# A change to a kernel

A Trainium2 kernel in raw Bass. Each change is traced through the code before it is run; then its result is given, and at the end why.

## The inputs

From the reference program:

~~~python
kernel_name = 'mk_adj_ffn_d2_adj_r2_7a9acd'
~~~

The reference program's inputs, by name, type and shape:

~~~text
x: float32 [64, 128, 128]
adj: float32 [64, 128, 128]
nodemask: float32 [64, 128]
L0_gnn_weight: float32 [128, 128]
L0_gnn_bias: float32 [128]
L0_ffn_router_w: float32 [8, 128]
L0_ffn_w1: float32 [8, 128, 128]
L0_ffn_b1: float32 [8, 128]
L0_ffn_w2: float32 [8, 128, 128]
L0_ffn_b2: float32 [8, 128]
L1_gnn_W: float32 [128, 128]
L1_gnn_b: float32 [128]
L1_gnn_a1: float32 [128]
L1_gnn_a2: float32 [128]
L1_gnn_att_b: float32 []
L1_ffn_Wr: float32 [128, 8]
L1_ffn_br: float32 [8]
L1_ffn_W1: float32 [8, 128, 256]
L1_ffn_b1: float32 [8, 256]
L1_ffn_W2: float32 [8, 256, 128]
L1_ffn_b2: float32 [8, 128]
L1_ffn_gamma: float32 [128]
L1_ffn_beta: float32 [128]
~~~

## The kernel

This version passes the check below. Parts that the changes do not touch are left out, as marked.

~~~python
import concourse.bass as bass
from concourse import mybir
from contextlib import ExitStack
fp32 = mybir.dt.float32
fp16 = mybir.dt.float16
int32 = mybir.dt.int32
ALU = mybir.AluOpType
ACT = mybir.ActivationFunctionType
AX = mybir.AxisListType
class Count:
    def __init__(self, sem, free=0):
        self.sem, self.free = sem, free
    def wait(self, eng, n):
        eng.wait_ge(self.sem, n + self.free)
class Chain:
    def __init__(self, eng, sem, base=0):
        self.eng, self.sem, self.base, self.n = eng, sem, base, 0
    def __call__(self, ins):
        self.n += 1
        ins.then_inc(self.sem, 1)
        self.eng.wait_ge(self.sem, self.base + self.n)
def graph_network(nc, x, adj, nodemask, g0_w, g0_b, f0_router, f0_w1, f0_b1, f0_w2, f0_b2,
                  g1_w, g1_b, g1_a1, g1_a2, g1_attb, f1_wr, f1_br, f1_w1, f1_b1, f1_w2, f1_b2,
                  gamma, beta, out):
    B, N, D = x.shape
    E = f0_router.shape[0]
    F = f1_w1.shape[2]
    HALVES = F // D
    T = 4
    GW = T * N
    G = B // T
    CAPACITY = float(-(-B * N * 5 // (4 * E)))
    EPS = 1e-5
    WS = 64.0
    BIG = -3.0e38
    ctx = ExitStack()
    with ctx:
        def sb(name, shape, dt=fp32):
            return ctx.enter_context(nc.sbuf_tensor(name, shape, dt))
        credits = []
        def count(name, free=0):
            c = Count(ctx.enter_context(nc.semaphore(name)), free)
            if free:
                credits.append(c)
            return c
        def sem(name):
            return ctx.enter_context(nc.semaphore(name))
        X = sb("X", [128, B * D])
# ... lines 49 to 52 left out
        XN = sb("XN", [128, 2, GW])
        ZT = sb("ZT", [128, 2, GW])
# ... lines 55 to 60 left out
        ident = sb("ident", [128, 128])
        ident16 = sb("ident16", [128, 128], fp16)
        ones = sb("ones", [128, 128])
        selector = sb("selector", [128, E, 128], fp16)
        rank = sb("rank", [128, E])
        two_ones = sb("two_ones", [128, 128], fp16)
        rows_in = sb("rows_in", [128, 128])
        cols = sb("cols", [128, 128])
        g0w = sb("g0w", [128, D])
        g0b = sb("g0b", [128, D])
        g1w = sb("g1w", [128, D])
        g1b = sb("g1b", [128, D])
        avec = sb("avec", [128, 4])
        attb = sb("attb", [128, 1])
        wr = sb("wr", [128, E])
        br = sb("br", [B, E])
        gam = sb("gam", [128, D])
        bet = sb("bet", [128, D])
        epst = sb("epst", [128, 1])
        router_h = sb("router_h", [128, E], fp16)
        router_l = sb("router_l", [128, E], fp16)
        raw = sb("raw", [128, 2 * E * D + 2 * E * F])
        w1raw = raw[:, 0:E * D]
        w2raw = raw[:, E * D:2 * E * D]
        m1raw = raw[:, 2 * E * D:2 * E * D + E * F]
        m2raw = raw[:, 2 * E * D + E * F:]
        w1h, w1l = sb("w1h", [128, E * D], fp16), sb("w1l", [128, E * D], fp16)
        w2h, w2l = sb("w2h", [128, E * D], fp16), sb("w2l", [128, E * D], fp16)
        m1h, m1l = sb("m1h", [128, E * F], fp16), sb("m1l", [128, E * F], fp16)
        b2raw = sb("b2raw", [128, D])
        b2w = sb("b2w", [128, D], fp16)
        b2t = sb("b2t", [128, D], fp16)
        mb1raw = XTl[:, :].bitcast(fp32)[0:64, E * D:E * D + E * F]
        mb1 = sb("mb1", [128, E * F], fp16)
        mb2 = sb("mb2", [E, D])
        mbt = XTh[0:64, 0:E * F]
        wTh, wTl = sb("wTh", [128, D], fp16), sb("wTl", [128, D], fp16)
        v12 = sb("v12", [128, 2])
        v1h, v1l = sb("v1h", [128, 128], fp16), sb("v1l", [128, 128], fp16)
        v2h, v2l = sb("v2h", [128, 128], fp16), sb("v2l", [128, 128], fp16)
        att_const = sb("att_const", [128, 1])
        lg = [ZT[:, 0, :], sb("gates", [128, B * E]), ZT[:, 1, :], adj_in[:, 3, :]]
        small = [sb(f"small{i}", [128, B]) for i in range(3)]
        cpad = sb("cpad", [128, 2, T, 128], fp16)
        cT = sb("cT", [128, 2, GW], fp16)
        h32 = adj_in
        hc32 = ZT
        hh = sb("hh", [128, 4, GW], fp16)
        hl = sb("hl", [128, 4, GW], fp16)
        def in_raw(k, n=2):
            return raw[:, k * GW:(k + n) * GW].rearrange("p (a c) -> p a c", a=n)
        sig, att, H = in_raw(0), in_raw(2), in_raw(4)
        U = in_raw(6)
        frac = sb("frac", [128, 2, 3 * T])
        xsum = sb("xsum", [128, B])
        r = [sb(f"r{i}", [B, E]) for i in range(6)]
        rc = [sb(f"rc{i}", [B, 1]) for i in range(8)]
        diag = sb("diag", [B, 4, B])
        gate = sb("gate", [128, 4, B])
        index = sb("index", [128, 2 * B], int32)
        mix = sb("mix", [B, 2, E])
        mixT = sb("mixT", [E, 2, B])
        b2sum = sb("b2sum", [128, D], fp16)
        b2high = sb("b2high", [128, D], fp16)
        pick = sb("pick", [128, B], fp16)
        hT = sb("hT", [128, 4, 2 * F])
        PS = ctx.enter_context(nc.psum_tensor("PS", [128, 8, 512], fp32))
        def bank(i):
            return PS[:, i, :]
        def tile(t, b, n=1, w=128):
            return t[:, bass.ds(b * w, n * w)]
        vec = sem("vec_own")
        scl = sem("act_own")
        pool = sem("pool_own")
        weights_loaded = sem("weights_loaded")
        big_loaded = sem("big_loaded")
        mid_high = sem("mid_high")
        late_high = sem("late_high")
        late_low = sem("late_low")
        ident_made = sem("ident_made")
        prep_pe = sem("prep_pe")
        prep_hi = sem("prep_hi")
# ... lines 143 to 165 left out
        logits_made = sem("logits_made")
# ... lines 167 to 194 left out
        n4_act = count("n4_act")
        n4_dve = count("n4_dve")
        n4_turned = count("n4_turned", 2)
        n4_kept = count("n4_kept", 2)
        n4h_saved = count("n4h_saved")
        n4l_saved = count("n4l_saved", 2)
        route_pe = sem("route_pe")
        route_dve = sem("route_dve")
# ... lines 203 to 219 left out
        CG = 4
        CB = CG * T
        CHUNKS = B // CB
        block = ctx.enter_context(nc.Block())
        @block.sync
        def _(sp):
# ... lines 226 to 231 left out
            with sp.Fori(0, G // 4) as it:
                for q in range(4):
                    g = it * 4 + q
                    adj_turned.wait(sp, it * 4 + (q - 3))
                    sp.dma_start(adj_in[:, q, :].rearrange("p (t d) -> p t d", t=T),
                                 adj[bass.ds(g * T, T), :, :].rearrange("t p d -> p t d")).then_inc(group_loaded[q], 16)
            for dst, src in (
                    (w1raw.rearrange("p (e f) -> p e f", e=E), f0_w1.rearrange("e d f -> d e f")),
# ... lines 240 to 252 left out
        SMALL, BIG_LOADS = 16 * (15 + 1 + 3 + 2), 16 * 4
        @block.gpsimd
        def _(g_):
# ... lines 256 to 270 left out
            def add_row(g, row):
                return g_.tensor_tensor(tile(X, g, 1, GW).rearrange("p (t d) -> p t d", t=T),
                                        tile(X, g, 1, GW).rearrange("p (t d) -> p t d", t=T),
                                        row[:, :].unsqueeze(1).broadcast_to([128, T, D]), ALU.add)
# ... lines 275 to 281 left out
            with g_.Fori(0, G // 2) as it:
                for p in range(2):
                    g = it * 2 + p
                    n2_act.wait(g_, g + 1)
                    n2_dve.wait(g_, g + 1)
                    g_.tensor_tensor(tile(X, g, 1, GW), tile(X, g, 1, GW), XN[:, p, :], ALU.add).then_inc(n2_added.sem, 1)
            with g_.Fori(0, G * E // 8) as it:
                for k in range(8):
# ... lines 290 to 294 left out
            def attend(g, p):
                sig_ready.wait(g_, g + 1)
                att_used.wait(g_, g - 1)
                g_.tensor_tensor(att[:, p, :], sig[:, p, :], tile(adjT, g, 1, GW), ALU.mult).then_inc(att_ready.sem, 1)
            def residual(g, p):
                u_saved.wait(g_, g + 1)
                g_.tensor_tensor(tile(X, g, 1, GW), U[:, p, :], tile(X, g, 1, GW), ALU.add).then_inc(x3_ready.sem, 1)
            g_.wait_ge(adj_masked, G)
            attend(0, 0)
# ... lines 304 to 310 left out
            with g_.Fori(0, G // 2) as it:
                for p in range(2):
                    g = it * 2 + p
                    n4_act.wait(g_, g + 1)
                    n4_dve.wait(g_, g + 1)
                    add_row(g, bet).then_inc(xb_ready.sem, 1)
            def fetch(g, p):
                n4l_saved.wait(g_, g + 1)
                f_made.wait(g_, (g - 1) * T)
                for dst, src in ((hh, XTh), (hl, XTl)):
                    ins = g_.tensor_copy(dst[:, p, :], tile(src, g, 1, GW))
                ins.then_inc(x_fetched.sem, 1)
# ... lines 323 to 326 left out
        def _(act):
            own = Chain(act, scl)
            def load(dst, src):
                act.dma_start(dst, src).then_inc(weights_loaded, 16)
# ... lines 331 to 350 left out
            def sqrt(k):
                act.wait_ge(moments, k)
                act.activation(ln_a[:, :], ln_c[:, :], ACT.Sqrt, bias=epst[:, :]).then_inc(sqrt_done, 1)
            def norm(dst, g, ready, rows=range(T)):
                for j in rows:
                    ins = act.activation(dst[:, j * D:(j + 1) * D], X[:, bass.ds(g * GW + j * D, D)], ACT.Identity,
                                         bias=nmr[:, bass.ds(g * T + j, 1)], scale=rstd[:, bass.ds(g * T + j, 1)])
                ins.then_inc(ready.sem, 1)
            act.wait_ge(weights_loaded, SMALL)
            act.wait_ge(ident_made, 1)
            own(act.activation(ident16[:, :], ident[:, :], ACT.Copy))
            act.wait_ge(prep_pe, 1)
            own(act.activation(cols[:, 0:B + 2 * E], bank(6)[:, 0:B + 2 * E], ACT.Copy))
            own(act.activation(wTh[:, :], bank(6)[:, 128:256], ACT.Copy, scale=WS))
            own(act.activation(v12[:, :], bank(6)[:, 256:258], ACT.Copy, scale=WS))
            own(act.activation(v1h[:, :], v12[:, 0:1].broadcast_to([128, 128]), ACT.Copy))
            own(act.activation(v2h[:, :], v12[:, 1:2].broadcast_to([128, 128]), ACT.Copy))
            own(act.activation(router_h[:, :], cols[:, B:B + E], ACT.Copy, scale=WS))
            own(act.activation(att_const[:, :], bank(6)[:, 258:259], ACT.Identity, bias=attb[:, :]))
            act.sem_inc(prep_hi, 1)
            sqrt(1)
            act.wait_ge(ln_ready, 1)
            def save_adj(g, q):
                adj_turned.wait(act, g + 1)
                act.activation(tile(adjT, g, 1, GW), bank(q % 2), ACT.Copy).then_inc(adjT_saved.sem, 1)
            def save_z(g, p):
                z_made.wait(act, g + 1)
                o_made.wait(act, g - 1)
                act.activation(ZT[:, p, :], bank(2 + p), ACT.Copy).then_inc(z_saved.sem, 1)
            def n1_norm(g, p):
                z_made.wait(act, g - 1)
                norm(XN[:, p, :], g, xn_act, (0, 1, 2))
            def g0_step(g, q):
                if not (isinstance(g, int) and g + 2 >= G):
                    n1_norm(g + 2, q % 2)
                    save_adj(g + 2, q + 2)
                if not (isinstance(g, int) and g + 1 >= G):
                    save_z(g + 1, (q + 1) % 2)
# ... lines 389 to 410 left out
            def n2_norm(g, p):
                n2_turned.wait(act, g - 1)
                n2_added.wait(act, g - 1)
                norm(XN[:, p, :], g, n2_act, (0, 1))
            def n2_high(g, p):
                n2_turned.wait(act, g + 1)
                act.activation(tile(XTh, g, 1, GW), bank(p), ACT.Copy).then_inc(n2h_saved.sem, 1)
            n2_norm(0, 0)
            with act.Fori(0, G // 2 - 1) as it:
# ... lines 420 to 427 left out
            def gelu(n, k):
                up_made.wait(act, n + 1)
                hc_ready.wait(act, n - 1)
                act.activation(h32[:, k % 2, :], bank(k % 2), ACT.Gelu, bias=cols[:, B + E + k % E:B + E + k % E + 1],
                               scale=1.0 / WS).then_inc(gelu_done.sem, 1)
            def high(n, k):
                hc_ready.wait(act, n + 1)
                down_made.wait(act, n - 3)
                act.activation(hh[:, k % 4, :], hc32[:, k % 2, :], ACT.Copy).then_inc(hh_ready.sem, 1)
            gelu(0, 0)
            for k in range(E):
# ... lines 439 to 452 left out
            def n3_norm(g, p):
                n3_turned.wait(act, g - 1)
                norm(XN[:, p, :], g, n3_ready)
            def n3_high(g, p):
                n3_turned.wait(act, g + 1)
                act.activation(hh[:, p, :], bank(0), ACT.Copy).then_inc(n3h_saved.sem, 1)
            def sigmoid(g, p):
                scores_made.wait(act, g + 1)
                att_ready.wait(act, g - 1)
                act.activation(sig[:, p, :], bank(1 + p), ACT.Sigmoid, bias=att_const[:, 0:1],
                               scale=1.0 / WS).then_inc(sig_ready.sem, 1)
            n3_norm(0, 0)
            n3_norm(1, 1)
# ... lines 466 to 474 left out
                    sigmoid(g + 1, 1 - p)
                    n3_norm(g + 4, p)
            n3_high(G - 2, 0)
            sigmoid(G - 3, 1)
            n3_high(G - 1, 1)
            sigmoid(G - 2, 0)
            sigmoid(G - 1, 1)
            sqrt(4)
            act.wait_ge(ln_ready, 4)
            def n4_norm(g, p):
                n4_turned.wait(act, g - 1)
                n4_kept.wait(act, g - 1)
                norm(XN[:, p, :], g, n4_act, (0, 1))
            def n4_high(g, p):
                n4_turned.wait(act, g + 1)
                act.activation(tile(XTh, g, 1, GW), bank(6 + p), ACT.Copy).then_inc(n4h_saved.sem, 1)
            n4_norm(0, 0)
            with act.Fori(0, G // 2 - 1) as it:
                for p in range(2):
                    n4_norm(it * 2 + (p + 1), 1 - p)
                    n4_high(it * 2 + p, p)
            n4_norm(G - 1, 1)
            n4_high(G - 2, 0)
            n4_high(G - 1, 1)
            act.wait_ge(route_dve, 2)
            act.activation(r[1][:, :], r[1][:, :], ACT.Exp).then_inc(route_act, 1)
            act.wait_ge(route_dve, 4)
            act.activation(r[1][:, :], r[1][:, :], ACT.Exp).then_inc(route_act, 1)
            act.wait_ge(route_dve, 5)
            act.activation(rc[5][:, :], rc[5][:, :], ACT.Exp).then_inc(route_act, 1)
            def gelu2(b, k):
                f_made.wait(act, b + 1)
                h_turned.wait(act, b - 3)
                act.activation(h32[:, k % 4, :], bank(k % 2), ACT.Gelu, scale=1.0 / WS).then_inc(g_ready.sem, 1)
            def gated(b, k):
                h_turned.wait(act, b + 1)
                y_made.wait(act, b - 3)
                act.activation(hT[:, k % 4, F:2 * F], bank(3 + k % 2 * 2)[:, 0:F], ACT.Copy,
                               scale=gate[:, 1, bass.ds(b, 1)]).then_inc(hT_act.sem, 1)
            def z_norm(b):
                z = tile(adjT, b)
                act.activation(z, z, ACT.Identity, bias=nmr[:, bass.ds(b, 1)],
                               scale=rstd[:, bass.ds(b, 1)]).then_inc(norm_ready.sem, 1)
            def z_root(c):
                act.wait_ge(z_moments, c + 1)
                at = bass.ds(c * CB, CB)
                act.activation(ln_a[:, at], ln_c[:, at], ACT.Sqrt, bias=epst[:, :]).then_inc(z_sqrt, 1)
            def chunk(c, first=False, last=False):
                for i in range(CG):
                    for k in range(T):
# ... lines 525 to 550 left out
        def _(dve):
            own = Chain(dve, vec)
            def low(dst, src, high_part):
                own(dve.scalar_tensor_tensor(dst, src, WS, high_part, ALU.mult, ALU.subtract))
            def finish_stats(k):
                me, qe, mo, qo = (stats[:, :, i] for i in (1, 2, 4, 5))
                own(dve.tensor_tensor(ln_b[:, :], me, mo, ALU.subtract))
                own(dve.tensor_tensor(ln_c[:, :], qe, qo, ALU.add))
                own(dve.scalar_tensor_tensor(ln_b[:, :], ln_b[:, :], 0.25, ln_b[:, :], ALU.mult, ALU.mult))
                own(dve.scalar_tensor_tensor(ln_c[:, :], ln_c[:, :], 1.0 / D, ln_b[:, :], ALU.mult, ALU.add))
                dve.sem_inc(moments, 1)
                own(dve.tensor_tensor(ln_b[:, :], me, mo, ALU.add))
                dve.wait_ge(sqrt_done, k)
                own(dve.reciprocal(rstd[:, :], ln_a[:, :]))
                own(dve.scalar_tensor_tensor(nmr[:, :], ln_b[:, :], -0.5, rstd[:, :], ALU.mult, ALU.mult))
                dve.sem_inc(ln_ready, 1)
            def group_stats(g, rows=range(T)):
                for j in rows:
                    ins = dve.bn_stats(stats[:, bass.ds(g * T + j, 1), :], tile(X, g * T + j))
                return ins
# ... lines 571 to 579 left out
            finish_stats(1)
            def norm(g, p, ready, rows=(2, 3)):
                for j in rows:
                    ins = dve.tensor_scalar(XN[:, p, j * D:(j + 1) * D], X[:, bass.ds(g * GW + j * D, D)],
                                            rstd[:, bass.ds(g * T + j, 1)], nmr[:, bass.ds(g * T + j, 1)],
                                            ALU.mult, ALU.add)
                ins.then_inc(ready.sem, 1)
            def n1_norm(g, p):
                z_made.wait(dve, g - 1)
                norm(g, p, xn_dve, (3,))
            def n1_add(g, p):
                o_made.wait(dve, g + 1)
                bias_added.wait(dve, g + 1)
                dve.tensor_tensor(tile(X, g, 1, GW), bank(4 + p), tile(X, g, 1, GW), ALU.add).then_inc(x1_saved.sem, 1)
            def n1_stats(g):
                x1_saved.wait(dve, g + 1)
                group_stats(g).then_inc(own_stats, 1)
            n1_norm(0, 0)
            n1_norm(1, 1)
            dve.wait_ge(prep_hi, 1)
            low(router_l[:, :], cols[:, B:B + E], router_h[:, :])
            low(wTl[:, :], bank(6)[:, 128:256], wTh[:, :])
            own(dve.tensor_tensor(v1l[:, :], v12[:, 0:1].broadcast_to([128, 128]), v1h[:, :], ALU.subtract))
            own(dve.tensor_tensor(v2l[:, :], v12[:, 1:2].broadcast_to([128, 128]), v2h[:, :], ALU.subtract))
            own(dve.tensor_copy(selector[:, :, :], ident[:, 0:E].unsqueeze(2).broadcast_to([128, E, 128])))
            own(dve.tensor_tensor(selector[:, :, :], selector[:, :, :],
                                  ident[:, 32:32 + E].unsqueeze(2).broadcast_to([128, E, 128]), ALU.add))
            own(dve.tensor_tensor(pick[:, :], ident[:, 0:B], ident[:, B:2 * B], ALU.add))
            own(dve.tensor_scalar(pick[:, :], pick[:, :], 1.0 / WS, None, ALU.mult))
            dve.sem_inc(prep_done, 1)
            n1_norm(2, 0)
            n1_add(0, 0)
            n1_norm(3, 1)
# ... lines 613 to 628 left out
            def n2_norm(g, p):
                n2_turned.wait(dve, g - 1)
                n2_added.wait(dve, g - 1)
                norm(g, p, n2_dve)
            def n2_low(g, p):
                n2h_saved.wait(dve, g + 1)
                dve.tensor_tensor(tile(XTl, g, 1, GW), bank(p), tile(XTh, g, 1, GW),
                                  ALU.subtract).then_inc(n2l_saved.sem, 1)
            n2_norm(0, 0)
            dve.wait_ge(mid_high, 1)
            low(w1l[:, :], w1raw, w1h[:, :])
            low(w2l[:, :], w2raw, w2h[:, :])
            low(b2w[64:64 + E, :], b2raw[64:64 + E, :], b2t[64:64 + E, :])
            dve.sem_inc(prep_done, 1)
            with dve.Fori(0, G // 2 - 1) as it:
                for p in range(2):
                    n2_norm(it * 2 + (p + 1), 1 - p)
                    n2_low(it * 2 + p, p)
            n2_norm(G - 1, 1)
            n2_low(G - 2, 0)
            n2_low(G - 1, 1)
            dve.wait_ge(logits_made, 1)
            def v3(t):
                return t.rearrange("p (b e) -> p b e", e=E)
            def wide(t):
                return t[:, :].unsqueeze(2).broadcast_to([128, B, E])
            L, O, K, M = lg[0], lg[1][:, :], lg[2], lg[3]
            m1, m2, kk = small
            rank3 = rank[:, :].unsqueeze(1).broadcast_to([128, B, E])
            own(dve.tensor_scalar(L, bank(7), 1.0 / WS, None, ALU.mult))
            own(dve.tensor_reduce(m1[:, :], v3(L), AX.X, ALU.max))
            own(dve.tensor_tensor(v3(M), v3(L), wide(m1), ALU.subtract))
            dve.sem_inc(exp_in, 1)
            own(dve.tensor_tensor(v3(K), v3(L), wide(m1), ALU.is_equal))
            own(dve.tensor_tensor(v3(K), v3(K), rank3, ALU.mult))
            own(dve.tensor_reduce(kk[:, :], v3(K), AX.X, ALU.max))
            own(dve.tensor_tensor(v3(O), v3(K), wide(kk), ALU.is_equal))
            own(dve.scalar_tensor_tensor(L, O, BIG, L, ALU.mult, ALU.add))
            own(dve.tensor_reduce(m2[:, :], v3(L), AX.X, ALU.max))
            own(dve.tensor_tensor(v3(K), v3(L), wide(m2), ALU.is_equal))
            own(dve.tensor_tensor(v3(K), v3(K), rank3, ALU.mult))
            own(dve.tensor_reduce(kk[:, :], v3(K), AX.X, ALU.max))
            own(dve.tensor_tensor(v3(K), v3(K), wide(kk), ALU.is_equal))
            own(dve.tensor_tensor(O, O, K, ALU.add))
            dve.wait_ge(exp_out, 1)
            own(dve.tensor_tensor(O, O, M, ALU.mult))
            own(dve.tensor_reduce(m1[:, :], v3(O), AX.X, ALU.add))
            own(dve.reciprocal(m1[:, :], m1[:, :]))
            own(dve.tensor_tensor(v3(O), v3(O), wide(m1), ALU.mult))
            def gates(g, p):
                c_turned.wait(dve, g - 1)
                src = O[:, bass.ds(g * T * E, T * E)].rearrange("p (t e) -> p t e", e=E)
                own_g(dve.tensor_scalar(cpad[:, p, :, 0:E], src, 1.0, None, ALU.mult))
                own_g(dve.tensor_scalar(cpad[:, p, :, 64:64 + E], src, 1.0, None, ALU.mult))
                dve.tensor_tensor(cpad[:, p, :, 32:32 + E], src, cpad[:, p, :, 0:E],
                                  ALU.subtract).then_inc(cpad_ready.sem, 1)
            def gates_copy(g, p):
                c_turned.wait(dve, g + 1)
                if not (isinstance(g, int) and g < 2):
                    down_made.wait(dve, g * E - E)
                dve.tensor_copy(cT[:, p, :], bank(6).bitcast(fp16)[:, 0:GW]).then_inc(c_saved.sem, 1)
            def gate_hidden(n, k):
                gelu_done.wait(dve, n + 1)
                cb_made.wait(dve, n + 1)
                hl_ready.wait(dve, n - 1)
                dve.tensor_tensor(hc32[:, k % 2, :], bank(2 + k % 2), h32[:, k % 2, :],
                                  ALU.mult).then_inc(hc_ready.sem, 1)
            def mask_adj(g):
                dve.tensor_tensor(tile(adjT, g, 1, GW).rearrange("p (t d) -> p t d", t=T),
                                  tile(adjT, g, 1, GW).rearrange("p (t d) -> p t d", t=T),
                                  cols[:, bass.ds(g * T, T)].unsqueeze(2).broadcast_to([128, T, D]),
                                  ALU.mult).then_inc(adj_masked, 1)
            def ffn_add(g, p):
                moe_made.wait(dve, g + 1)
                dve.scalar_tensor_tensor(tile(X, g, 1, GW), bank(4 + p), 1.0 / WS, tile(X, g, 1, GW),
                                         ALU.mult, ALU.add).then_inc(x2_saved.sem, 1)
            def ffn_stats(g, rows):
                x2_saved.wait(dve, g + 1)
                ins = group_stats(g, rows)
                if T - 1 in rows:
                    ins.then_inc(own_stats, 1)
            def extras(g, k, p):
                if k == 1:
                    mask_adj(g)
                elif k == 4:
                    ffn_add(g - 1, p)
                elif k in (5, 6):
                    ffn_stats(g - 1, range(k * 2 - 10, k * 2 - 8))
# ... lines 717 to 750 left out
            def n3_low(g, p):
                n3h_saved.wait(dve, g + 1)
                dve.tensor_tensor(hl[:, p, :], bank(0), hh[:, p, :], ALU.subtract).then_inc(n3l_saved.sem, 1)
            def project(g, p):
                proj_made.wait(dve, g + 1)
                att_used.wait(dve, g - 1)
                dve.scalar_tensor_tensor(H[:, p, :].rearrange("p (t d) -> p t d", t=T),
                                         bank(3 + p).rearrange("p (t d) -> p t d", t=T), 1.0 / WS,
                                         g1b[:, :].unsqueeze(1).broadcast_to([128, T, D]),
                                         ALU.mult, ALU.add).then_inc(h_saved.sem, 1)
            def attended(g, p, chain):
                att_used.wait(dve, g + 1)
# ... lines 763 to 774 left out
            def x3_stats(g):
                x3_ready.wait(dve, g + 1)
                group_stats(g).then_inc(own_stats, 1)
            LINKS3 = 5
            def g1_step(g, q, base):
                if 1 <= base <= G:
                    attended(g - 1, (q - 1) % 2, Chain(dve, frac_own, (g - 1) * LINKS3))
                if base + 2 < G:
                    n3_low(g + 2, q % 2)
                if base >= 2:
                    x3_stats(g - 2)
                if base + 1 < G:
                    project(g + 1, (q + 1) % 2)
# ... lines 788 to 791 left out
            g1_step(1, 1, 1)
            with dve.Fori(1, G // 2 - 1) as it:
                for p in range(2):
                    g1_step(it * 2 + p, p, 2)
            for g in range(G - 2, G + 2):
                g1_step(g, g % 2, g)
            done_stats += G
            dve.wait_ge(own_stats, done_stats)
            finish_stats(4)
            def n4_norm(g, p):
                n4_turned.wait(dve, g - 1)
                n4_kept.wait(dve, g - 1)
                norm(g, p, n4_dve)
            def n4_low(g, p):
                n4_act.wait(dve, g + 1)
                n4_dve.wait(dve, g + 1)
                dve.tensor_scalar(tile(adjT, g, 1, GW), XN[:, p, :], 1.0, None, ALU.mult).then_inc(n4_kept.sem, 1)
                n4h_saved.wait(dve, g + 1)
                dve.tensor_tensor(tile(XTl, g, 1, GW), bank(6 + p), tile(XTh, g, 1, GW),
                                  ALU.subtract).then_inc(n4l_saved.sem, 1)
            n4_norm(0, 0)
            with dve.Fori(0, G // 2 - 1) as it:
                for p in range(2):
                    n4_norm(it * 2 + (p + 1), 1 - p)
                    n4_low(it * 2 + p, p)
            n4_norm(G - 1, 1)
            n4_low(G - 2, 0)
            n4_low(G - 1, 1)
            dve.wait_ge(route_pe, 1)
            own(dve.tensor_copy(xsum[:, :], bank(5)[:, 0:B]))
            dve.sem_inc(route_dve, 1)
            dve.wait_ge(route_pe, 2)
            def row(t, n=E):
                return t[:, 0:1].broadcast_to([B, n])
            own(dve.scalar_tensor_tensor(r[0][:, :], bank(2)[0:B, 0:E], 1.0 / N, br[:, :], ALU.mult, ALU.add))
            own(dve.tensor_reduce(rc[0][:, :], r[0][:, :], AX.X, ALU.max))
            own(dve.tensor_tensor(r[1][:, :], r[0][:, :], row(rc[0]), ALU.subtract))
            dve.sem_inc(route_dve, 1)
            dve.wait_ge(route_act, 1)
            own(dve.tensor_reduce(rc[1][:, :], r[1][:, :], AX.X, ALU.add))
            own(dve.reciprocal(rc[1][:, :], rc[1][:, :]))
            own(dve.tensor_tensor(r[2][:, :], r[1][:, :], row(rc[1]), ALU.mult))
            dve.sem_inc(route_dve, 1)
            dve.wait_ge(route_pe, 3)
            own(dve.tensor_scalar(r[3][:, :], bank(3)[0:B, 0:E], float(N), CAPACITY, ALU.mult, ALU.max))
            own(dve.reciprocal(r[4][:, :], r[3][:, :]))
            own(dve.tensor_scalar(r[4][:, :], r[4][:, :], CAPACITY, None, ALU.mult))
            own(dve.tensor_scalar(r[3][:, :], r[3][:, :], CAPACITY, None, ALU.is_gt))
            own(dve.tensor_scalar(r[4][:, :], r[4][:, :], -1.0, None, ALU.add))
            own(dve.tensor_tensor(r[4][:, :], r[4][:, :], r[3][:, :], ALU.mult))
            own(dve.tensor_scalar(r[4][:, :], r[4][:, :], 1.0, None, ALU.add))
            own(dve.tensor_tensor(r[0][:, :], r[2][:, :], r[4][:, :], ALU.mult))
            own(dve.tensor_reduce(rc[0][:, :], r[0][:, :], AX.X, ALU.max))
            own(dve.tensor_tensor(r[1][:, :], r[0][:, :], row(rc[0]), ALU.subtract))
            dve.sem_inc(route_dve, 1)
            dve.wait_ge(route_act, 2)
            own(dve.tensor_reduce(rc[1][:, :], r[1][:, :], AX.X, ALU.add))
            own(dve.reciprocal(rc[1][:, :], rc[1][:, :]))
            own(dve.tensor_tensor(r[0][:, :], r[1][:, :], row(rc[1]), ALU.mult))
            for i, (m, k) in enumerate(((rc[0], rc[2]), (rc[1], rc[3]))):
                own(dve.tensor_reduce(m[:, :], r[0][:, :], AX.X, ALU.max))
                own(dve.tensor_tensor(r[2][:, :], r[0][:, :], row(m), ALU.is_equal))
                own(dve.tensor_tensor(r[2][:, :], r[2][:, :], rank[0:B, :], ALU.mult))
                own(dve.tensor_reduce(k[:, :], r[2][:, :], AX.X, ALU.max))
                if i == 0:
                    own(dve.tensor_tensor(r[2][:, :], r[2][:, :], row(k), ALU.is_equal))
                    own(dve.scalar_tensor_tensor(r[0][:, :], r[2][:, :], BIG, r[0][:, :], ALU.mult, ALU.add))
            own(dve.tensor_tensor(rc[5][:, :], rc[1][:, :], rc[0][:, :], ALU.subtract))
            dve.sem_inc(route_dve, 1)
            dve.wait_ge(route_act, 3)
            own(dve.tensor_scalar(rc[6][:, :], rc[5][:, :], 1.0, None, ALU.add))
            own(dve.reciprocal(rc[6][:, :], rc[6][:, :]))
            own(dve.tensor_tensor(rc[7][:, :], rc[5][:, :], rc[6][:, :], ALU.mult))
            for i, (c, w) in enumerate(((rc[2], rc[6]), (rc[3], rc[7]))):
                own(dve.tensor_scalar(mix[:, i, :], rank[0:B, :], c[:, 0:1], w[:, 0:1], ALU.is_equal, ALU.mult))
            own(dve.tensor_tensor(mix[:, 0, :], mix[:, 0, :], mix[:, 1, :], ALU.add))
            for c in (rc[2], rc[3]):
                own(dve.tensor_scalar(c[:, :], c[:, :], -float(F), float(E * F), ALU.mult, ALU.add))
            for i, c in enumerate((rc[6], rc[7], rc[2], rc[3])):
                own(dve.tensor_scalar(diag[:, i, :], ident[0:B, 0:B], c[:, 0:1], None, ALU.mult))
            dve.sem_inc(route_dve, 1)
            dve.wait_ge(route_pe, 4)
            own(dve.tensor_copy(gate[:, :, :], bank(2)[:, 0:4 * B].rearrange("p (i b) -> p i b", i=4)))
            own(dve.tensor_copy(index[:, :].rearrange("p (b k) -> p k b", k=2), gate[:, 2:4, :]))
            dve.sem_inc(route_ready, 1)
            own(dve.tensor_copy(mixT[:, :, :], bank(6)[0:E, 0:B].unsqueeze(1).broadcast_to([E, 2, B])))
            dve.sem_inc(route_dve, 1)
            dve.wait_ge(route_pe, 5)
            own(dve.tensor_scalar(b2high[:, :], bank(7)[:, 0:D], WS, None, ALU.mult))
            own(dve.tensor_copy(b2sum[0:B, :], b2high[0:B, :]))
            low(b2sum[B:2 * B, :], bank(7)[B:2 * B, 0:D], b2high[B:2 * B, :])
            dve.sem_inc(route_ready, 1)
            z_own = sem("z_own")
            out_own = sem("out_own")
            chunk_own = sem("chunk_own")
            def gated(b, k):
                h_turned.wait(dve, b + 1)
                y_made.wait(dve, b - 3)
                dve.tensor_scalar(hT[:, k % 4, 0:F], bank(2 + k % 2 * 2)[:, 0:F], gate[:, 0, bass.ds(b, 1)], None,
                                  ALU.mult).then_inc(hT_dve.sem, 1)
            def z_sum(b, k):
                y_made.wait(dve, b + 1)
                dve.tensor_tensor(tile(adjT, b), bank(6 + k % 2)[:, 0:D], tile(adjT, b), ALU.add).then_inc(y_saved.sem, 1)
            def z_stats(b):
                y_saved.wait(dve, b + 1)
                dve.bn_stats(stats[:, bass.ds(b, 1), :], tile(adjT, b)).then_inc(z_own, 1)
            def z_begin(c, link):
                at = bass.ds(c * CB, CB)
                me, qe, mo, qo = (stats[:, at, i] for i in (1, 2, 4, 5))
                dve.wait_ge(z_own, c * CB + CB)
                link(dve.tensor_tensor(ln_b[:, at], me, mo, ALU.subtract))
                link(dve.tensor_tensor(ln_c[:, at], qe, qo, ALU.add))
                link(dve.scalar_tensor_tensor(ln_b[:, at], ln_b[:, at], 0.25, ln_b[:, at], ALU.mult, ALU.mult))
                link(dve.scalar_tensor_tensor(ln_c[:, at], ln_c[:, at], 1.0 / D, ln_b[:, at], ALU.mult, ALU.add))
                dve.sem_inc(z_moments, 1)
                link(dve.tensor_tensor(ln_b[:, at], me, mo, ALU.add))
            def z_end(c, link):
                at = bass.ds(c * CB, CB)
                dve.wait_ge(z_sqrt, c + 1)
                link(dve.reciprocal(rstd[:, at], ln_a[:, at]))
                link(dve.scalar_tensor_tensor(nmr[:, at], ln_b[:, at], -0.5, rstd[:, at], ALU.mult, ALU.mult))
                dve.sem_inc(z_ln, 1)
            def finish_group(g):
                norm_ready.wait(dve, g * T + T)
                dve.tensor_tensor(tile(adjT, g, 1, GW).rearrange("p (t d) -> p t d", t=T),
                                  tile(adjT, g, 1, GW).rearrange("p (t d) -> p t d", t=T),
                                  gam[:, :].unsqueeze(1).broadcast_to([128, T, D]), ALU.mult).then_inc(out_own, 1)
                xb_ready.wait(dve, g + 1)
                dve.wait_ge(out_own, g + 1)
                dve.tensor_tensor(tile(X, g, 1, GW), tile(adjT, g, 1, GW), tile(X, g, 1, GW),
                                  ALU.add).then_inc(out_ready.sem, 1)
            LINKS = 7
            def chunk(c, first=False, last=False):
                for i in range(CG):
                    for k in range(T):
# ... lines 927 to 950 left out
        def _(pe):
            def product(dst, parts, **kw):
                for i, (a, c) in enumerate(parts):
                    ins = pe.matmul(dst, a, c, start=(i == 0), stop=(i == len(parts) - 1))
                return ins
            def turn_adj(g, loads, q):
                pe.wait_ge(group_loaded[q], loads * 16)
                adjT_saved.wait(pe, g - 1)
                for j in range(T):
                    ins = pe.transpose(bank(q % 2)[:, j * N:(j + 1) * N], adj_in[:, q, j * N:(j + 1) * N], ident[:, :])
                ins.then_inc(adj_turned.sem, 1)
            def prepare():
                pe.wait_ge(weights_loaded, SMALL)
                pe.wait_ge(ident_made, 1)
                pe.transpose(bank(6)[:, 0:B + 2 * E], rows_in[0:B + 2 * E, :], ident[0:B + 2 * E, 0:B + 2 * E])
                pe.transpose(bank(6)[:, 128:256], g1w[:, :], ident[:, :])
                pe.matmul(bank(6)[:, 256:258], g1w[:, :], avec[:, 0:2], start=True, stop=True)
                b_wide = avec[:, 2:3].broadcast_to([128, 128])
                pe.matmul(bank(6)[:, 258:259], b_wide, avec[:, 0:1], start=True, stop=False)
                pe.matmul(bank(6)[:, 258:259], b_wide, avec[:, 1:2], start=False, stop=True).then_inc(prep_pe, 1)
            def g0_z(g, p):
                xn_act.wait(pe, g + 1)
                xn_dve.wait(pe, g + 1)
                adjT_saved.wait(pe, g + 1)
                z_saved.wait(pe, g - 1)
                for j in range(T):
                    ins = pe.matmul(bank(2 + p)[:, j * N:(j + 1) * N], XN[:, p, j * D:(j + 1) * D],
                                    adjT[:, bass.ds(g * GW + j * N, N)], start=True, stop=True)
                ins.then_inc(z_made.sem, 1)
            def g0_out(g, p):
                z_saved.wait(pe, g + 1)
                x1_saved.wait(pe, g - 1)
                for j in range(T):
                    ins = pe.matmul(bank(4 + p)[:, j * D:(j + 1) * D], ZT[:, p, j * N:(j + 1) * N], g0w[:, :],
                                    start=True, stop=True)
                ins.then_inc(o_made.sem, 1)
            def g0_step(g, it, q):
                if q < 2 or not isinstance(g, int):
                    turn_adj(g + 2, it + (1 if q < 2 else 2), (q + 2) % 4)
                g0_out(g, q % 2)
                if not (isinstance(g, int) and g + 1 >= G):
                    g0_z(g + 1, (q + 1) % 2)
# ... lines 993 to 997 left out
                for q in range(4):
                    g0_step(it * 4 + q, it, q)
            for q in range(4):
                g0_step(G - 4 + q, G // 4 - 1, q)
            pe.wait_ge(prep_done, 1)
            def n2_turn(g, p):
                n2_act.wait(pe, g + 1)
                n2_dve.wait(pe, g + 1)
                n2l_saved.wait(pe, g - 1)
                for j in range(T):
                    ins = pe.transpose(bank(p)[:, j * N:(j + 1) * N], XN[:, p, j * D:(j + 1) * D], ident[:, :])
                ins.then_inc(n2_turned.sem, 1)
            def route(g, p):
                n2l_saved.wait(pe, g + 1)
                for j in range(T):
                    xh, xl = (tile(t, g * T + j) for t in (XTh, XTl))
                    ins = product(bank(7)[:, bass.ds(g * T * E + j * E, E)],
                                  [(xh, router_h[:, :]), (xh, router_l[:, :]), (xl, router_h[:, :])])
                return ins
            n2_turn(0, 0)
            n2_turn(1, 1)
            with pe.Fori(0, G // 2 - 1) as it:
                for p in range(2):
                    n2_turn(it * 2 + (p + 2), p)
                    route(it * 2 + p, p)
            route(G - 2, 0)
            route(G - 1, 1).then_inc(logits_made, 1)
            pe.wait_ge(prep_done, 2)
            def turn_gates(g, p):
                cpad_ready.wait(pe, g + 1)
                if not (isinstance(g, int) and g < 1):
                    c_saved.wait(pe, g)
                for j in range(T):
                    ins = pe.transpose(bank(6).bitcast(fp16)[:, j * N:(j + 1) * N], cpad[:, p, j, :], ident16[:, :])
                ins.then_inc(c_turned.sem, 1)
            def up(g, k):
                n = g * E + k
                gelu_done.wait(pe, n - 1)
                e = k % E
                w = slice(e * D, (e + 1) * D)
                xh, xl = (tile(t, g, 1, GW) for t in (XTh, XTl))
                product(bank(k % 2), [(w1h[:, w], xh), (w1l[:, w], xh), (w1h[:, w], xl)]).then_inc(up_made.sem, 1)
            def spread(g, k, p):
                n = g * E + k
                hc_ready.wait(pe, n - 1)
                if k == 0:
                    c_saved.wait(pe, g + 1)
                pe.matmul(bank(2 + k % 2), selector[:, k, :], cT[:, p, :], start=True, stop=True).then_inc(cb_made.sem, 1)
            def down(g, k, p):
                n = g * E + k
# ... lines 1048 to 1064 left out
            LAG = 3
            def first_step(g, k, p, last=False):
                up(g, k)
                spread(g, k, p)
                if k == 1 and not last:
                    turn_gates(g + 1, 1 - p)
# ... lines 1071 to 1093 left out
            def n3_turn(g, p):
                n3_ready.wait(pe, g + 1)
                if not (isinstance(g, int) and g < 1):
                    n3l_saved.wait(pe, g)
                for j in range(T):
                    ins = pe.transpose(bank(0)[:, j * N:(j + 1) * N], XN[:, p, j * D:(j + 1) * D], ident[:, :])
                ins.then_inc(n3_turned.sem, 1)
# ... lines 1101 to 1145 left out
            g1_project(G - 1, 1)
            g1_attend(G - 2, 0)
            g1_attend(G - 1, 1)
            sums_read.wait(pe, G)
            u_saved.wait(pe, G)
            with pe.Fori(0, G // 2) as it:
                for p in range(2):
                    g = it * 2 + p
                    n4_act.wait(pe, g + 1)
                    n4_dve.wait(pe, g + 1)
                    n4l_saved.wait(pe, g - 1)
                    for j in range(T):
                        pe.matmul(bank(5)[:, bass.ds(g * T + j, 1)], XN[:, p, j * D:(j + 1) * D], ones[:, 0:1],
                                  start=True, stop=True)
                    for j in range(T):
                        ins = pe.transpose(bank(6 + p)[:, j * N:(j + 1) * N], XN[:, p, j * D:(j + 1) * D], ident[:, :])
                    ins.then_inc(n4_turned.sem, 1)
            n4_turned.wait(pe, G)
            pe.sem_inc(route_pe, 1)
            pe.wait_ge(route_dve, 1)
            pe.matmul(bank(2)[0:B, 0:E], xsum[:, :], wr[:, :], start=True, stop=True).then_inc(route_pe, 1)
            pe.wait_ge(route_dve, 3)
            pe.matmul(bank(3)[0:B, 0:E], ones[0:B, 0:B], r[2][:, :], start=True, stop=True).then_inc(route_pe, 1)
            pe.wait_ge(route_dve, 6)
            pe.matmul(bank(2)[:, 0:4 * B], ones[0:B, :], diag[:, :, :].rearrange("p i b -> p (i b)"),
                      start=True, stop=True)
            n4l_saved.wait(pe, G)
            pe.transpose(bank(6)[0:E, 0:B], mix[:, 0, :], ident[0:B, 0:B]).then_inc(route_pe, 1)
            pe.wait_ge(route_dve, 7)
            pe.matmul(bank(7)[:, 0:D], mixT[:, :, :].rearrange("e k b -> e (k b)"), mb2[:, :],
                      start=True, stop=True).then_inc(route_pe, 1)
            pe.wait_ge(route_ready, 1)
            pe.wait_ge(late_low, 1)
            AHEAD = 2
            def experts(b, n):
                _, v = nc.values_load_multi_w_load_instructions(
                    index[0:1, bass.ds(b * 2, 2 * n)], engines=(mybir.EngineType.PE,), min_val=0, max_val=(E - 1) * F,
                    skip_runtime_bounds_check_because="the index of an expert's first column")
                return [(v[2 * i], v[2 * i + 1]) for i in range(n)]
            def ffn_up(b, k, es):
                g_ready.wait(pe, b - 1)
                s = slice(k % T * N, (k % T + 1) * N)
                xh, xl = hh[:, k // T % 2, s], hl[:, k // T % 2, s]
                for i, e in enumerate(es):
                    at = bass.ds(e, F)
                    ins = product(bank(k % 2)[:, i * F:(i + 1) * F], [(xh, m1h[:, at]), (xh, m1l[:, at]), (xl, m1h[:, at]),
                                                                      (two_ones[:, :], mb1[:, at])])
                ins.then_inc(f_made.sem, 1)
            def ffn_turn(b, k):
                g_ready.wait(pe, b + 1)
                hT_act.wait(pe, b - 1)
                hT_dve.wait(pe, b - 1)
                for i in range(2 * HALVES):
                    ins = pe.transpose(bank(2 + k % 2 * 2 + i // HALVES)[:, i % HALVES * N:(i % HALVES + 1) * N],
                                       h32[:, k % 4, i * N:(i + 1) * N], ident[:, :])
                ins.then_inc(h_turned.sem, 1)
            def ffn_down(b, k, es):
                hT_act.wait(pe, b + 1)
                hT_dve.wait(pe, b + 1)
                y_saved.wait(pe, b - 1)
                parts = [(hT[:, k % 4, (i * HALVES + h) * N:(i * HALVES + h + 1) * N], m2raw[:, bass.ds(e + h * D, D)])
                         for i, e in enumerate(es) for h in range(HALVES)]
                parts.append((pick[:, bass.ds(b, 1)].broadcast_to([128, N]), b2sum[:, :]))
                product(bank(6 + k % 2)[:, 0:D], parts).then_inc(y_made.sem, 1)
            first = experts(0, AHEAD)
            x_fetched.wait(pe, 1)
# ... lines 1212 to 1214 left out
            pe.wait_ge(route_ready, 2)
            def group_round(it, q, last=False):
                es = experts(it * (2 * T) + q * T, T if last else T + AHEAD)
                for k in range(T):
                    if not (last and k >= T - AHEAD):
                        if k == T - AHEAD:
                            x_fetched.wait(pe, it * 2 + (q + 2))
                        ffn_up(it * (2 * T) + (q * T + k + AHEAD), q * T + k + AHEAD, es[k + AHEAD])
                    if not (last and k == T - 1):
                        ffn_turn(it * (2 * T) + (q * T + k + 1), k + 1)
                    ffn_down(it * (2 * T) + (q * T + k), k, es[k])
# ... lines 1226 to 1230 left out
_INS = ['x', 'adj', 'nodemask', 'L0_gnn_weight', 'L0_gnn_bias', 'L0_ffn_router_w', 'L0_ffn_w1', 'L0_ffn_b1',
        'L0_ffn_w2', 'L0_ffn_b2', 'L1_gnn_W', 'L1_gnn_b', 'L1_gnn_a1', 'L1_gnn_a2', 'L1_gnn_att_b', 'L1_ffn_Wr',
        'L1_ffn_br', 'L1_ffn_W1', 'L1_ffn_b1', 'L1_ffn_W2', 'L1_ffn_b2', 'L1_ffn_gamma', 'L1_ffn_beta']
def kernel(**inputs):
# ... lines 1235 to 1240 left out
    for name in _INS:
# ... lines 1242 to 1245 left out
        args.append(nc.dram_tensor(f"in_{name}", a.shape, _mybir.dt.from_np(a.dtype), kind="ExternalInput").ap())
    shape = arrays["in_x"].shape
    args.append(nc.dram_tensor("out_dram", shape, _mybir.dt.float32, kind="ExternalOutput").ap())
# ... lines 1249 to 1252 left out
~~~

## The check

Each version is built for the chip and then run in the instruction-level simulator with its race detector on. The run must end, and the outputs must be finite and agree with the reference within bounds. A version can fail by a data race, a semaphore race, a deadlock, NaN or inf, wrong values, a read of memory that it has not written, or a refusal by the build. The simulator fills memory that was never written with NaN and refuses most reads of bytes that still belong to an earlier tile.

## Change 1, to the kernel above

~~~diff
--- before.py
+++ after.py
@@ -77,8 +77,7 @@
         gam = sb("gam", [128, D])
         bet = sb("bet", [128, D])
         epst = sb("epst", [128, 1])
-        router_h = sb("router_h", [128, E], fp16)
-        router_l = sb("router_l", [128, E], fp16)
+        router = sb("router", [128, 2 * E], fp16)
         raw = sb("raw", [128, 2 * E * D + 2 * E * F])
         w1raw = raw[:, 0:E * D]
         w2raw = raw[:, E * D:2 * E * D]
@@ -127,6 +126,7 @@
         PS = ctx.enter_context(nc.psum_tensor("PS", [128, 8, 512], fp32))
         def bank(i):
             return PS[:, i, :]
+        logits = PS[:, 6:8, :].rearrange("p a c -> p (a c)")
         def tile(t, b, n=1, w=128):
             return t[:, bass.ds(b * w, n * w)]
         vec = sem("vec_own")
@@ -365,7 +365,7 @@
             own(act.activation(v12[:, :], bank(6)[:, 256:258], ACT.Copy, scale=WS))
             own(act.activation(v1h[:, :], v12[:, 0:1].broadcast_to([128, 128]), ACT.Copy))
             own(act.activation(v2h[:, :], v12[:, 1:2].broadcast_to([128, 128]), ACT.Copy))
-            own(act.activation(router_h[:, :], cols[:, B:B + E], ACT.Copy, scale=WS))
+            own(act.activation(router[:, 0:E], cols[:, B:B + E], ACT.Copy, scale=WS))
             own(act.activation(att_const[:, :], bank(6)[:, 258:259], ACT.Identity, bias=attb[:, :]))
             act.sem_inc(prep_hi, 1)
             sqrt(1)
@@ -484,7 +484,7 @@
             def n4_norm(g, p):
                 n4_turned.wait(act, g - 1)
                 n4_kept.wait(act, g - 1)
-                norm(XN[:, p, :], g, n4_act, (0, 1))
+                norm(XN[:, p, :], g, n4_act, (0, 1, 2))
             def n4_high(g, p):
                 n4_turned.wait(act, g + 1)
                 act.activation(tile(XTh, g, 1, GW), bank(6 + p), ACT.Copy).then_inc(n4h_saved.sem, 1)
@@ -597,7 +597,7 @@
             n1_norm(0, 0)
             n1_norm(1, 1)
             dve.wait_ge(prep_hi, 1)
-            low(router_l[:, :], cols[:, B:B + E], router_h[:, :])
+            low(router[:, E:2 * E], cols[:, B:B + E], router[:, 0:E])
             low(wTl[:, :], bank(6)[:, 128:256], wTh[:, :])
             own(dve.tensor_tensor(v1l[:, :], v12[:, 0:1].broadcast_to([128, 128]), v1h[:, :], ALU.subtract))
             own(dve.tensor_tensor(v2l[:, :], v12[:, 1:2].broadcast_to([128, 128]), v2h[:, :], ALU.subtract))
@@ -655,7 +655,9 @@
             L, O, K, M = lg[0], lg[1][:, :], lg[2], lg[3]
             m1, m2, kk = small
             rank3 = rank[:, :].unsqueeze(1).broadcast_to([128, B, E])
-            own(dve.tensor_scalar(L, bank(7), 1.0 / WS, None, ALU.mult))
+            halves = logits.rearrange("p (b i e) -> p b i e", i=2, e=E)
+            own(dve.tensor_scalar(v3(L), halves[:, :, 0, :], 1.0 / WS, None, ALU.mult))
+            own(dve.scalar_tensor_tensor(v3(L), halves[:, :, 1, :], 1.0 / WS, v3(L), ALU.mult, ALU.add))
             own(dve.tensor_reduce(m1[:, :], v3(L), AX.X, ALU.max))
             own(dve.tensor_tensor(v3(M), v3(L), wide(m1), ALU.subtract))
             dve.sem_inc(exp_in, 1)
@@ -801,12 +803,14 @@
             def n4_norm(g, p):
                 n4_turned.wait(dve, g - 1)
                 n4_kept.wait(dve, g - 1)
-                norm(g, p, n4_dve)
+                norm(g, p, n4_dve, (3,))
             def n4_low(g, p):
                 n4_act.wait(dve, g + 1)
                 n4_dve.wait(dve, g + 1)
                 dve.tensor_scalar(tile(adjT, g, 1, GW), XN[:, p, :], 1.0, None, ALU.mult).then_inc(n4_kept.sem, 1)
                 n4h_saved.wait(dve, g + 1)
+                dve.tensor_reduce(xsum[:, bass.ds(g * T, T)], bank(6 + p).rearrange("p (t n) -> p t n", t=T),
+                                  AX.X, ALU.add)
                 dve.tensor_tensor(tile(XTl, g, 1, GW), bank(6 + p), tile(XTh, g, 1, GW),
                                   ALU.subtract).then_inc(n4l_saved.sem, 1)
             n4_norm(0, 0)
@@ -817,10 +821,9 @@
             n4_norm(G - 1, 1)
             n4_low(G - 2, 0)
             n4_low(G - 1, 1)
+            n4l_saved.wait(dve, G)
+            dve.sem_inc(route_dve, 1)
             dve.wait_ge(route_pe, 1)
-            own(dve.tensor_copy(xsum[:, :], bank(5)[:, 0:B]))
-            dve.sem_inc(route_dve, 1)
-            dve.wait_ge(route_pe, 2)
             def row(t, n=E):
                 return t[:, 0:1].broadcast_to([B, n])
             own(dve.scalar_tensor_tensor(r[0][:, :], bank(2)[0:B, 0:E], 1.0 / N, br[:, :], ALU.mult, ALU.add))
@@ -832,7 +835,7 @@
             own(dve.reciprocal(rc[1][:, :], rc[1][:, :]))
             own(dve.tensor_tensor(r[2][:, :], r[1][:, :], row(rc[1]), ALU.mult))
             dve.sem_inc(route_dve, 1)
-            dve.wait_ge(route_pe, 3)
+            dve.wait_ge(route_pe, 2)
             own(dve.tensor_scalar(r[3][:, :], bank(3)[0:B, 0:E], float(N), CAPACITY, ALU.mult, ALU.max))
             own(dve.reciprocal(r[4][:, :], r[3][:, :]))
             own(dve.tensor_scalar(r[4][:, :], r[4][:, :], CAPACITY, None, ALU.mult))
@@ -870,13 +873,13 @@
             for i, c in enumerate((rc[6], rc[7], rc[2], rc[3])):
                 own(dve.tensor_scalar(diag[:, i, :], ident[0:B, 0:B], c[:, 0:1], None, ALU.mult))
             dve.sem_inc(route_dve, 1)
-            dve.wait_ge(route_pe, 4)
+            dve.wait_ge(route_pe, 3)
             own(dve.tensor_copy(gate[:, :, :], bank(2)[:, 0:4 * B].rearrange("p (i b) -> p i b", i=4)))
             own(dve.tensor_copy(index[:, :].rearrange("p (b k) -> p k b", k=2), gate[:, 2:4, :]))
             dve.sem_inc(route_ready, 1)
             own(dve.tensor_copy(mixT[:, :, :], bank(6)[0:E, 0:B].unsqueeze(1).broadcast_to([E, 2, B])))
             dve.sem_inc(route_dve, 1)
-            dve.wait_ge(route_pe, 5)
+            dve.wait_ge(route_pe, 4)
             own(dve.tensor_scalar(b2high[:, :], bank(7)[:, 0:D], WS, None, ALU.mult))
             own(dve.tensor_copy(b2sum[0:B, :], b2high[0:B, :]))
             low(b2sum[B:2 * B, :], bank(7)[B:2 * B, 0:D], b2high[B:2 * B, :])
@@ -1007,21 +1010,23 @@
                 for j in range(T):
                     ins = pe.transpose(bank(p)[:, j * N:(j + 1) * N], XN[:, p, j * D:(j + 1) * D], ident[:, :])
                 ins.then_inc(n2_turned.sem, 1)
-            def route(g, p):
+            def route(g):
                 n2l_saved.wait(pe, g + 1)
                 for j in range(T):
                     xh, xl = (tile(t, g * T + j) for t in (XTh, XTl))
-                    ins = product(bank(7)[:, bass.ds(g * T * E + j * E, E)],
-                                  [(xh, router_h[:, :]), (xh, router_l[:, :]), (xl, router_h[:, :])])
+                    pe.matmul(logits[:, bass.ds((g * T + j) * 2 * E, 2 * E)], xh, router[:, :],
+                              start=True, stop=False, skip_group_check=True)
+                    ins = pe.matmul(logits[:, bass.ds((g * T + j) * 2 * E, E)], xl, router[:, 0:E],
+                                    start=False, stop=True, skip_group_check=True)
                 return ins
             n2_turn(0, 0)
             n2_turn(1, 1)
             with pe.Fori(0, G // 2 - 1) as it:
                 for p in range(2):
                     n2_turn(it * 2 + (p + 2), p)
-                    route(it * 2 + p, p)
-            route(G - 2, 0)
-            route(G - 1, 1).then_inc(logits_made, 1)
+                    route(it * 2 + p)
+            route(G - 2)
+            route(G - 1).then_inc(logits_made, 1)
             pe.wait_ge(prep_done, 2)
             def turn_gates(g, p):
                 cpad_ready.wait(pe, g + 1)
@@ -1155,13 +1160,8 @@
                     n4_dve.wait(pe, g + 1)
                     n4l_saved.wait(pe, g - 1)
                     for j in range(T):
-                        pe.matmul(bank(5)[:, bass.ds(g * T + j, 1)], XN[:, p, j * D:(j + 1) * D], ones[:, 0:1],
-                                  start=True, stop=True)
-                    for j in range(T):
                         ins = pe.transpose(bank(6 + p)[:, j * N:(j + 1) * N], XN[:, p, j * D:(j + 1) * D], ident[:, :])
                     ins.then_inc(n4_turned.sem, 1)
-            n4_turned.wait(pe, G)
-            pe.sem_inc(route_pe, 1)
             pe.wait_ge(route_dve, 1)
             pe.matmul(bank(2)[0:B, 0:E], xsum[:, :], wr[:, :], start=True, stop=True).then_inc(route_pe, 1)
             pe.wait_ge(route_dve, 3)
~~~

### Trace

1. Hunks in order.
 a. `router_h`, `router_l` become one fp16 tile `router` [128, 2E], high half in 0:E, low half in E:2E.
 b. `logits` is a [128, 1024] fp32 view of PSUM banks 6 and 7.
 c. ACT writes `router[:, 0:E]`.
 d. ACT `n4_norm` takes rows 0, 1, 2.
 e. DVE `low` writes `router[:, E:2 * E]`.
 f. DVE builds L from two halves of `logits` in two instructions.
 g. DVE `n4_norm` takes row 3; `n4_low` gains a `tensor_reduce` into `xsum`.
 h. DVE waits on `n4l_saved` for G, increments `route_dve`, then waits for `route_pe` 1; the copy from bank 5 is gone.
 i. The later `route_pe` waits drop by one: 2, 3, 4.
 j. PE `route` issues two matmuls per sample instead of three.
 k. PE loses the ones-matmuls into bank 5, `n4_turned.wait(pe, G)` and `pe.sem_inc(route_pe, 1)`.

2. Sizes. The old code read `bank(7)` whole as L [128, B*E], so B*E = 512. `ident[:, B:2 * B]` fits 128 columns at B = 64, which gives E = 8, T = 4, G = 16, GW = 512. Then `logits` needs B*2E = 1024 columns, exactly two banks.

3. Does any matmul output cross a bank? Sample s writes columns 16s to 16s+15. Sample 0 has 0-15, sample 31 has 496-511 (end of bank 6), sample 32 has 512-527 (start of bank 7), sample 63 has 1008-1023. Since 512/16 = 32, none crosses.

4. Do the written bits survive the changed accumulation? For sample s, `xh` with `start=True` clears the bank's bits, overwrites 16 columns and sets their bits. The next PE instruction, `xl` with `start=False`, covers the first 8 of those columns, whose bits are set, so it adds. Nothing else on PE comes between the two. Sample s+1's start clears bits only; the Trainium skill's PSUM page says the data stay, so earlier sums remain readable. Columns 8-15 get their only write from the first matmul. Both matmuls pass `skip_group_check=True`, so the interleaved start/stop marks are declared deliberate.

5. Arithmetic of the halves. Columns 0-7 hold xh·h + xl·h, columns 8-15 hold xh·l. DVE takes `halves[:, :, 0, :]` times 1/WS into L, then adds `halves[:, :, 1, :]` times 1/WS. That is the former three-term sum in another order, differing only at fp32 rounding level. The view "p (b i e)" with i=2, e=8 gives b = 64, matching `v3(L)` [128, 64, 8]. The second instruction has one PSUM input and one SBUF input, which is legal. The read spans two banks, and the advanced-details page states that one instruction may read several PSUM banks on TRN2. `own` orders the first write of L before the second read.

6. Is bank 6 free when `route` first writes it? Its earlier contents come from `prepare`. ACT reads them up to `att_const`, each through `own`, then increments `prep_hi`. DVE waits `prep_hi`, reads bank 6 in `low(wTl...)` through `own`, then increments `prep_done`. PE has `pe.wait_ge(prep_done, 1)` before `n2_turn`, hence before `route`. Layer 0's printed steps use banks 0 to 5.

7. Who writes bank 6 after `route`, possibly while DVE reads logits? `turn_gates` does, but only after `cpad_ready.wait(pe, g + 1)`. DVE increments that in `gates`, which follows the whole chained routing sequence and so both PSUM reads. `up` and `spread` write banks 0 to 3. DVE's own read waits `logits_made`, set by the last `xl` matmul, and PE matmuls complete in program order. No unordered access results.

8. Writers of `router`: ACT writes 0:E before `prep_hi`; DVE reads that and writes E:2E after `prep_hi`, before `prep_done`; PE reads after `prep_done`. Every byte has a writer before its reader. All operands start at partition 0.

9. The n4 split. ACT now writes row 2 of `XN[:, p]`. Its waits `n4_turned.wait(act, g - 1)` and `n4_kept.wait(act, g - 1)` cover both readers of group g-2, PE and DVE's copy into `adjT`. At g = 0 and 1 the credits let these through; the older readers were `n3_turn`, and ACT has waited for the last of them inside `n3_high(G - 1, 1)`. Consumers (PE, `n4_low`, gpsimd's `add_row`) wait both `n4_act` and `n4_dve`, so which engine makes row 2 does not matter. Rows 0-2 plus 3 cover all four.

10. The new reduce. `bank(6 + p)` holds the transposes, partition d, column j*128+n, so summing over n gives the node sum for feature d of sample g*4+j. The removed matmul, XN transposed times ones, gave the same number. Output columns run 0-3 at g=0, 28-31 at g=7, 60-63 at g=15; all 64 are written. It sits after `n4h_saved.wait(dve, g + 1)`, so the transposes are done and ACT's read of this bank is over. No PE write intervenes: PE's next write of this bank is group g+2, behind `n4l_saved.wait(pe, g + 1)` in effect, and that increment is on the `tensor_tensor` after the reduce.

11. The reduce carries no increment itself; is PE's read of `xsum` ordered? The following `tensor_tensor` is later in DVE's strict FIFO and carries `n4l_saved`. The VectorE page says the next operation, if it is held, does not start until the pipe empties, though it warns that this is no data fence for a consecutive dependent DVE read. Here the `tensor_tensor` does not read `xsum`. The reader is PE, after `n4l_saved.wait(dve, G)` and then `dve.sem_inc(route_dve, 1)`. That last wait needs the completion of group 15's `tensor_tensor`, an instruction behind every reduce. Output is fp32, so no low-precision question arises.

12. Semaphore numbers. `route_pe` on PE: xsum matmul makes 1, the ones matmul 2, the mix transpose 3, the mb2 matmul 4. DVE waits 1, 2, 3, 4 for exactly those. `route_dve` still goes 1 (n4 done), 2, 3, 4, 5, 6, 7, so ACT's waits at 2, 4, 5 and PE's at 1, 3, 6, 7 keep their meaning. With `free` = 2 the DVE wait is for 18, reached after 2 credits and 16 increments.

13. Removed waits. `n4_turned.wait(pe, G)` guarded only bank 5's sums. PE now stops at `route_dve` 1, which implies all turns, ACT saves and DVE reads of banks 6 and 7. No cycle: DVE's wait needs ACT `n4_high` and PE's loop, neither of which needs `route_dve`. Bank 2's older reader is ACT's `sigmoid`, earlier on ACT than `n4_high`, so it is also covered.

14. The unprinted parts of `attended`, `chunk`, `down`, `g1_attend`, `g1_project` and `kernel` are not judged; nothing printed ties them to the changed names.

15. Weighing. No fault was found. The riskiest new access is the unincremented reduce into `xsum` read by PE, closed by `n4l_saved.wait(dve, G)` before the `route_dve` increment; next is bank 6 as logits, closed by `pe.wait_ge(prep_done, 1)` and `cpad_ready`. The residual risk is a builder's or race detector's view of these. The forecast is a pass.

Verdict before the run: it passes the check (chance of passing: 86 in 100).

### Result

The version passed the check.

## Why change 1 passed

A near version failed with a data race:

~~~text
PsumBankConflict: PSUM bank conflict (core 0): DVE READ(PS) and the earlier Activation READ(PS) both use PSUM bank 6, partitions 0-31, and nothing orders them: the earlier instruction is Activation instruction #529 and engine DVE is only synchronized with Activation instructions through #525.
Prior Instruction I-1379 : ACT Activation out=[dt.float16@XTh_set:R[Activation_tmp_1377][[8192, 128], [1, 512]]] in=[dt.float32@PS_set+3072:[[4096, 128], [1, 512]], 0, 1, 0] func=ActivationFunctionType.Copy  update:S[n4h_saved]++1
[cut]
~~~

From that version to this one:

~~~diff
--- before.py
+++ after.py
@@ -809,8 +809,7 @@
                 n4_dve.wait(dve, g + 1)
                 dve.tensor_scalar(tile(adjT, g, 1, GW), XN[:, p, :], 1.0, None, ALU.mult).then_inc(n4_kept.sem, 1)
-                n4_turned.wait(dve, g + 1)
+                n4h_saved.wait(dve, g + 1)
                 dve.tensor_reduce(xsum[:, bass.ds(g * T, T)], bank(6 + p).rearrange("p (t n) -> p t n", t=T),
                                   AX.X, ALU.add)
-                n4h_saved.wait(dve, g + 1)
                 dve.tensor_tensor(tile(XTl, g, 1, GW), bank(6 + p), tile(XTh, g, 1, GW),
                                   ALU.subtract).then_inc(n4l_saved.sem, 1)
@@ -823,4 +822,5 @@
             n4_low(G - 2, 0)
             n4_low(G - 1, 1)
+            n4l_saved.wait(dve, G)
             dve.sem_inc(route_dve, 1)
             dve.wait_ge(route_pe, 1)
~~~

The weakest place is the new `tensor_reduce` in `n4_low`. It reads `bank(6 + p)`, which ACT's `n4_high` also reads with `act.activation(tile(XTh, g, 1, GW), bank(6 + p), ACT.Copy)`. In the near version both waited only for the transposes, so nothing ordered the two readers.

The rule is from the Trainium skill's PSUM page: two engines on one bank and quadrant at once collide, reads against reads included. The message enforces it.

`n4h_saved.wait(dve, g + 1)` now stands before the reduce. ACT's copy increments `n4h_saved` on completion, so its read is over when DVE begins.

The near version ran the reduce after only `n4_turned.wait(dve, g + 1)` and placed the `n4h_saved` wait below it. Its message names an ACT copy out of `PS_set+3072` (6 × 512, so bank 6) that updates `n4h_saved`, with DVE synchronized only through Activation #525 while the copy is #529. The DVE side is printed only as `READ(PS)`; it is the reduce, since the `tensor_tensor` stood below the `n4h_saved` wait in both versions. On a chip, colliding readers mostly get wrong data by that page; not run.

Before the change DVE's only read of that bank in `n4_low` was the `tensor_tensor`, already below `n4h_saved`.

The trace in hindsight. Step 10 decided it: "ACT's read of this bank is over" is the line that separates this version from the racing one. Step 9 is loose in naming `add_row` a consumer of `XN`: it reads none of it, and waits because it overwrites the `X` that both norms read.

The ranking in step 15 put the reduce's unincremented write to `xsum` first and bank 6 as `logits` next, and left out the bank shared with ACT, where the near version failed.

Step 2's guess of B = 64 agrees with the message's row of 8192 = 64 × 128. The recounts of 18 for `n4l_saved`, four `route_pe` and seven `route_dve` increments hold.

Step 7 leans on left-out lines for where `gates` is called and for which bank `down` writes. The pass settles the detector's view of `xsum` and `logits`, nothing about the chip.

To carry over. When a change adds a second engine's read of a PSUM bank, check that it is also ordered with the other reader, by a wait that implies one of the two reads complete, directly or through a chain, and not only after the writer: two reads of one bank and quadrant also collide.
